# A change to a kernel

A Trainium2 kernel in raw Bass. Each change is traced through the code before it is run; then its result is given, and at the end why.

## The inputs

The reference program's inputs, by name, type and shape:

~~~text
x: float32 [8, 128, 512]
ctx_4096: float32 [8, 128, 512]
fside_Bx32xSxS2_0: float32 [8, 32, 128, 128]
mask_BxSxS2_bk0: bool [8, 128, 128]
L0_attn_up_w: float32 [128, 512]
L0_attn_gate_w: float32 [128, 512]
L0_attn_local_point: float32 [128]
L0_attn_local_approx_output: float32 [512, 128]
L0_attn_fuse_weight: float32 [512, 128, 6]
L0_attn_discount_factor: float32 [6]
L0_attn_ffn_gate_w: float32 [1248, 512]
L0_attn_ffn_up_w: float32 [1248, 512]
L0_attn_ffn_down_w: float32 [512, 1248]
L0_xattn_Wq: float32 [512, 4096]
L0_xattn_Wk: float32 [512, 4096]
L0_xattn_Wv: float32 [512, 4096]
L0_xattn_Wo: float32 [4096, 512]
L0_ffn_W_org: float32 [512, 512]
L0_ffn_lora_down: float32 [8, 512, 64]
L0_ffn_lora_up: float32 [8, 64, 512]
L0_ffn_lora_keys: float32 [8, 128]
L0_ffn_Wq: float32 [128, 512]
L1_attn_qkv_w: float32 [12288, 512]
L1_attn_out_w: float32 [512, 4096]
L1_attn_gate_w: float32 [4096, 512]
L1_attn_norm_w: float32 [4096]
L1_xattn_Wq: float32 [512, 512]
L1_xattn_Wk: float32 [512, 128]
L1_xattn_Wv: float32 [512, 128]
L1_xattn_Wo: float32 [512, 512]
L1_ffn_weight_q3: int8 [8192, 12]
L1_ffn_weight_norm: float32 [8192, 1]
L1_ffn_bias: float32 [512]
~~~

## The kernel

This version passes the check below. Parts that the changes do not touch are left out, as marked.

~~~python
import numpy as np
import concourse.bass as bass
from concourse import mybir
from contextlib import ExitStack
FP32 = mybir.dt.float32
F32R = mybir.dt.float32r
I32 = mybir.dt.int32
U8 = mybir.dt.uint8
ACT = mybir.ActivationFunctionType
ALU = mybir.AluOpType
AX = mybir.AxisListType
P = 128
B, S, D = 8, 128, 512
T = B * S
KC = D // P
HALF = T // 2
HB = B // 2
NSLOT, PIECE = 5, 1024
TAYLOR = 7
FG = 5
FPAD = FG * 256
HG = 16
E, R = 8, 64
KVH, GQ, HD = 8, 4, 16
EPS = 1e-5
MASKED = 1e30
PJ_PER = dict(ln=B, taylor=4, ffn=FG * 8, l0x=HG * 16, l0f=2 * B, l1a=HG * 20, l1xv=4, l1f=4)
# ... lines 28 to 34 stand in the diff
             ("V", 2), ("T", 3), ("F", 3), ("O", 2), ("V", 3), ("F", 4), ("S", 0), ("O", 3), ("F", 5), ("F", 6),
             ("F", 7)]
L1A_STEPS = [("F", 0), ("V", 0), ("F", 1), ("O", 0), ("V", 1), ("F", 2), ("O", 1), ("V", 2), ("F", 3), ("O", 2),
             ("V", 3), ("F", 4), ("O", 3), ("F", 5), ("S", 0), ("F", 6), ("F", 7), ("F", 8), ("F", 9)]
def halves(engine, groups, half, tail=True):
    last = groups - 1
    half((0, 0), None)
    with engine.Fori(0, last) as i:
        half((i, 1), (i, 0))
# ... lines 44 to 47 left out
def starts(order, per):
    at, out = 0, {}
    for name in order:
        out[name] = at
        at += per["ln" if name[:2] == "ln" else name]
    return out
PJ = starts(PJ_ORDER, PJ_PER)
HI = starts(PJ_ORDER, {k: v if k in ("ln", "l1f") else 0 for k, v in PJ_PER.items()})
OU = starts(OU_ORDER, OU_PER)
SC = dict(l0x=0, l1a=HG * B, l1x=2 * HG * B)
# ... lines 58 to 64 stand in the diff
    ffn=[1, 1, 1],
    l0x={3: 1, 4: 1, 0: 1 + FG, 1: 1 + FG},
    l0f={2: 1 + FG, 3: 1 + HG, 4: 1 + HG, 0: 1 + FG + HG, 1: 1 + FG + HG},
    l0f_up=2 + FG,
    l1a={3: 2 + HG, 4: 2 + HG, 0: 2 + FG + HG, 1: 2 + FG + HG, 2: 3 + FG},
    l1x={3: 2 + 2 * HG, 4: 2 + 2 * HG, 0: 2 + FG + 2 * HG, 1: 2 + FG + 2 * HG, 2: 3 + FG + HG},
    l1x_o=3 + 2 * HG,
)
L0X_SLOTS, L0F_SLOTS, L1A_SLOTS = (3, 4, 0, 1), (2, 3, 4, 0, 1), (3, 4, 0, 1, 2)
def build(nc, a):
    ctx = ExitStack()
    with ctx:
# ... lines 77 to 80 left out
        def sem(name):
            return ctx.enter_context(nc.semaphore(name))
        RAW = sb("raw", [P, NSLOT, PIECE])
        WH = sb("w_hi", [P, NSLOT, PIECE], F32R)
        WL = sb("w_lo", [P, NSLOT, PIECE], F32R)
        X = sb("x", [P, B, D])
        XTH = sb("xt_hi", [P, KC, T], F32R)
        XTL = sb("xt_lo", [P, KC, T], F32R)
        with ExitStack() as shared:
            KW = shared.enter_context(nc.sbuf_tensor("keys_whole", [P, 2, T], FP32))
        CH = sb("ctx_hi", [P, KC, T], F32R)
        CL = sb("ctx_lo", [P, KC, T], F32R)
# ... lines 93 to 99 left out
        AH = sb("act_hi", [P, NA], F32R)
# ... lines 101 to 105 left out
        AL = sb("act_lo", [P, NA], F32R)
# ... lines 107 to 117 left out
        PR = sb("probs", [P, 4, 512])
        DT = sb("decay", [P, 256])
        IDN = sb("identity", [P, P])
        BIAS = sb("bias", [P, D])
        Q3 = sb("q3_packed", [P, 4, 16 * 3], I32)
        QN = sb("q3_norm", [P, 4, 16])
# ... lines 124 to 126 left out
        ST = sb("bn_stats", [P, B, 6])
        MV = sb("bn_mean_var", [P, B, 2])
        VE = sb("var_eps", [P, B])
        SD = sb("std", [P, B])
        RS = sb("rstd", [P, B])
        LP = sb("local_point", [P, 1])
        DC = sb("discount", [P, 6])
        CE = sb("coef_exp", [P, 6])
        MX = sb("row_max", [P, 4, 4])
        NM = sb("neg_max", [P, 4, 4])
# ... lines 137 to 140 left out
        KEYS = sb("lora_keys", [P, E])
        with ExitStack() as shared:
            QI = shared.enter_context(nc.sbuf_tensor("q3_int", [P, 4, 64, 3], I32))
        LQ = sb("lora_wq", [P, KC, P])
        SEL = sb("expert_rows", [E, KC, P])
# ... lines 146 to 151 left out
        LCR = sb("lora_coef_rows", [P, KC, B])
        NW = sb("norm_w", [P, 2 * HG])
        ONE = sb("one", [P, 1])
        BM = sb("block_mask", [P, 2])
        SS = sb("mean_sq", [P, B])
        SSD = sb("mean_sq_std", [P, B])
        YR = sb("y_scale", [P, B])
        pj = [psum("pj0"), psum("pj1")]
        sc = [psum("sc0"), psum("sc1")]
# ... lines 161 to 168 stand in the diff
        w_ready = [sem(f"w_ready{s}") for s in range(NSLOT)]
        dve_gate = sem("dve_gate")
        c_in, c_hi, c_ready = [sem("c_in0"), sem("c_in1")], sem("c_hi"), sem("c_ready")
        passed = sem("passed")
        ln_stat, ln_aggr, ln_var, ln_std, ln_rstd, ln_x = (sem(n) for n in
            ("ln_stat", "ln_aggr", "ln_var", "ln_std", "ln_rstd", "ln_x"))
        lt_full, lt_hi, lt_done = sem("lt_full"), sem("lt_hi"), sem("lt_done")
        pj_full, pj_hi, pj_done = sem("pj_full"), sem("pj_hi"), sem("pj_done")
        ou_full, x_done = sem("ou_full"), sem("x_done")
        sc_full, sc_done = sem("sc_full"), sem("sc_done")
        tp_full, tp_done = sem("tp_full"), sem("tp_done")
        pv_full, ct_hi, pv_done = sem("pv_full"), sem("ct_hi"), sem("pv_done")
        ce_ready, ta_d, ta_k, ta_t, ta_hi, ta_lo = (sem(n) for n in
            ("ce_ready", "ta_d", "ta_k", "ta_t", "ta_hi", "ta_lo"))
        ff_sg, ff_hi, ff_lo = (sem(n) for n in ("ff_sg", "ff_hi", "ff_lo"))
        m_ready, fm_ready = sem("m_ready"), [sem("fm_ready0"), sem("fm_ready1")]
        sx_nm, sx_exp, sx_sm, sx_rc, sx_pn = (sem(n) for n in ("sx_nm", "sx_exp", "sx_sm", "sx_rc", "sx_pn"))
        lf_pe, lf_v, lf_a, lf_hi, lf_lo = (sem(n) for n in
            ("lf_pe", "lf_v", "lf_a", "lf_hi", "lf_lo"))
        la_ssq = sem("la_ssq")
        y_zero, la_sg, la_gt, la_sqa, la_gfhi, la_gflo = (
            sem(n) for n in ("y_zero", "la_sg", "la_gt", "la_sqa", "la_gfhi", "la_gflo"))
        la_ss, la_v, la_a, la_y = sem("la_ss"), sem("la_v"), sem("la_a"), sem("la_y")
        pads_zero, pad_ready, on_done = sem("pads_zero"), sem("pad_ready"), sem("on_done")
        kr_full, kr_out, kx_ready, q_full, q_out = (sem(n) for n in ("kr_full", "kr_out", "kx_ready", "q_full", "q_out"))
        gs_full, lx_nm, lx_exp, lx_sum, lx_rc, lx_pn, tn_full, tn_out, pg_full, lx_on = (sem(n) for n in
            ("gs_full", "lx_nm", "lx_exp", "lx_sum", "lx_rc", "lx_pn", "tn_full", "tn_out", "pg_full", "lx_on"))
        dq, w_deq, bias_added = sem("dq"), sem("w_deq"), sem("bias_added")
        def f32(ap):
            return ap.bitcast(FP32)
# ... lines 199 to 221 left out
        SG = PR[:, 0, :]
        def part(t, j):
            return t[:, j // 2, (j % 2) * 256:(j % 2 + 1) * 256]
        def score(j):
            return sc[j // 2][:, (j % 2) * 256:(j % 2 + 1) * 256]
        def turned_probs(j):
            return tp[:, (j % 2) * 256:(j % 2 + 1) * 256]
        def nth(base, i, per, j):
            return i * per + (base + j), (base + j) % 2
        taylor_banks = [[ou[0], ou[1], sc[0], sc[1]], [tp, pv, ou[0], ou[1]]]
        key_banks = [[sc[0], sc[1]], [pv, tp]]
# ... lines 233 to 239 stand in the diff
                if not isinstance(k, int) or k > 0:
                    sp.wait_ge(w_ready[s], k)
                sp.dma_start(RAW[:, s, :], src).then_inc(w_in[s], 16)
            def load_ctx(c):
# ... lines 244 to 255 stand in the diff
                load(s, SLOT["ffn"][s], a["ffn_w"][0, s])
            def load_l0x(i, n):
                s = L0X_SLOTS[n]
                src = a["l0x_w"][i, n] if isinstance(i, int) else a["l0x_w"][bass.ds(i, 1), n].rearrange("a p n -> (a p) n")
                load(s, i + SLOT["l0x"][s], src)
            def load_sides(i):
                for hf in range(2):
                    sp.wait_ge(sx_nm, i * B + (hf + 1) * HB)
                    src = a["side"][i, hf] if isinstance(i, int) else a["side"][bass.ds(i, 1), hf].rearrange("a p n -> (a p) n")
                    sp.dma_start(FS[:, hf].rearrange("p b h s -> p (b h s)"), src).then_inc(fs_in[hf], 16)
            sp.wait_ge(ta_lo, 2 * TAYLOR)
# ... lines 267 to 270 left out
            with sp.Fori(1, FG) as i:
                for s in range(3):
                    load(s, i + SLOT["ffn"][s], a["ffn_w"][bass.ds(i, 1), s].rearrange("a p n -> (a p) n"))
            load_ctx(2)
            load_ctx(3)
            sp.wait_ge(c_ready, KC)
            load(2, SLOT["l0f"][2], a["l0f_w"][0])
            with sp.Fori(0, HG - 1) as i:
# ... lines 279 to 286 left out
            for n in range(1, 5):
                load(L0F_SLOTS[n], SLOT["l0f"][L0F_SLOTS[n]], a["l0f_w"][n])
            load(2, SLOT["l0f_up"], a["l0f_w"][NSLOT])
            with sp.Fori(0, HG) as i:
                for n, s in enumerate(L1A_SLOTS):
                    load(s, i + SLOT["l1a"][s], a["l1a_w"][bass.ds(i, 1), n].rearrange("a p n -> (a p) n"))
                sp.wait_ge(sc_done, i * B + 2 + SC["l1a"])
                sp.dma_start(DT[:], a["decay"][bass.ds(i, 1)].rearrange("a p n -> (a p) n")).then_inc(dt_in, 16)
            for n, s in enumerate((3, 4, 0, 1, 2)):
                load(s, SLOT["l1x"][s], a["l1x_w"][n])
            load(3, SLOT["l1x_o"], a["l1x_w"][NSLOT])
            for b in range(B):
                sp.wait_ge(x_done, OU["l1f"] + b + 1)
                sp.dma_start(a["out"][b], X[:, b, :]).then_inc(out_done, 16)
            sp.wait_ge(out_done, 16 * B)
        @block.gpsimd
        def _(pool):
# ... lines 304 to 307 left out
            def split_lo(s, k):
                pool.wait_ge(w_hi[s], k + 1)
                pool.tensor_tensor(WL[:, s, :], RAW[:, s, :], f32(WH[:, s, :]), ALU.subtract).then_inc(w_ready[s], 1)
            def split(s, k, free=None):
                pool.wait_ge(w_in[s], k * 16 + 16)
                hold(*([free] if free else []))
                pool.tensor_tensor(WH[:, s, :], RAW[:, s, :], ONE[:].broadcast_to((P, PIECE)), ALU.mult).then_inc(w_hi[s], 1)
                pool.wait_ge(w_hi[s], k + 1)
                pool.tensor_tensor(WL[:, s, :], RAW[:, s, :], f32(WH[:, s, :]), ALU.subtract).then_inc(w_ready[s], 1)
            def split_ctx():
                for c in range(KC):
                    src = FSF[:, (c % 2) * T:(c % 2 + 1) * T]
                    pool.wait_ge(c_in[c % 2], 16 * (c // 2 + 1))
                    pool.tensor_tensor(CH[:, c, :], src, ONE[:].broadcast_to((P, T)), ALU.mult).then_inc(c_hi, 1)
# ... lines 322 to 333 stand in the diff
                split(2, i + SLOT["ffn"][2], (ou_full, i * B + OU["ffn"]))
            split_ctx()
            def add_masks(i):
                for hf in range(2):
                    pool.wait_ge(fs_in[hf], i * 16 + 16)
                    for h in range(2):
                        pool.tensor_tensor(FS[:, hf, :, h, :], FS[:, hf, :, h, :], M[:, hf * HB:(hf + 1) * HB, :],
                                           ALU.add).then_inc(fm_ready[hf], 1)
            pool.wait_ge(ln_x, 2 * B)
            split(0, SLOT["l0x"][0], (pj_full, PJ["l0x"]))
            pool.wait_ge(m_ready, 1)
            add_masks(0)
            split(1, SLOT["l0x"][1])
            split(2, SLOT["l0f"][2], (ou_full, OU["l0x"]))
            with pool.Fori(1, HG) as i:
                for s in L0X_SLOTS[:3]:
                    split_lo(s, i + SLOT["l0x"][s])
                add_masks(i)
                split_lo(1, i + SLOT["l0x"][1])
# ... lines 353 to 357 left out
            pool.wait_ge(ln_x, 3 * B)
# ... lines 359 to 361 left out
            split(3, SLOT["l1a"][3], (pj_full, PJ["l0f"] + B))
            split(4, SLOT["l1a"][4], (pj_full, PJ["l0f"] + 2 * B))
            split(0, SLOT["l1a"][0])
            pool.wait_ge(ln_x, 4 * B)
            split(1, SLOT["l1a"][1], (ou_full, OU["l0f"] + B))
            split(2, SLOT["l1a"][2])
# ... lines 368 to 371 left out
            def both_heads(hf):
                at = slice(hf * HB, (hf + 1) * HB)
                pool.wait_ge(la_sqa, (HG - 1) * B + (hf + 1) * HB + 2)
                pool.tensor_tensor(SQ[:, at, 0:S], SQ[:, at, 0:S], SQ[:, at, S:2 * S], ALU.add).then_inc(la_ssq, 1)
# ... lines 376 to 381 left out
            def block_keys(n):
# ... lines 383 to 386 left out
                pool.tensor_tensor(KX[:, n % 2, :].rearrange("p (j s) -> p j s", j=2),
                                   KW[:, part, b * S:(b + 1) * S].unsqueeze(1).broadcast_to((P, 2, S)),
                                   BM[:].unsqueeze(2).broadcast_to((P, 2, S)), ALU.mult).then_inc(kx_ready, 1)
            def pad_values(b):
                if b >= 2:
                    pool.wait_ge(pg_full, 2 * (b - 1))
                for part in range(2):
                    v = V1 + b * P + part * 64
                    dst = pads(b)[:, part * P:(part + 1) * P].rearrange("p (k w) -> p k w", w=2 * HD)
                    pool.tensor_tensor(dst[:, :, part * HD:(part + 1) * HD],
                                       AF[:, v:v + 64].rearrange("p (k w) -> p k w", w=HD),
                                       ONE[:].unsqueeze(2).broadcast_to((P, KG, HD)), ALU.mult).then_inc(pad_ready, 1)
            def normalise(n, g):
                pool.wait_ge(lx_rc, n * KG + g + 1)
                p = PR[:, g, :].rearrange("p (h s) -> p h s", h=GQ)
                pool.tensor_tensor(p, p, RC[:, g * GQ:(g + 1) * GQ].unsqueeze(2).broadcast_to((P, GQ, S)),
                                   ALU.mult).then_inc(lx_pn, 1)
# ... lines 404 to 409 left out
            pool.wait_ge(pj_done, PJ["l1xv"] + 4)
# ... lines 411 to 422 left out
        def _(pe):
# ... lines 424 to 428 left out
            def pj_free(n):
                if not isinstance(n, int) or n >= 2:
                    pe.wait_ge(pj_done, n - 1)
# ... lines 432 to 434 left out
            def layer_norm(l):
                turn(l, range(B))
            def turn(l, batches):
                for b in batches:
                    n = PJ[f"ln{l}"] + b
                    pe.wait_ge(ln_x, B * l + b + 1)
                    pj_free(n)
                    for c in range(KC):
                        last = pe.transpose(pj[n % 2][:, c * P:(c + 1) * P], PR[:, b % 2, c * P:(c + 1) * P], IDN[:])
                    last.then_inc(pj_full, 1)
            def turn_rows(l, batches):
                for b in batches:
                    pe.wait_ge(ln_x, B * l + b + 1)
                    if LT[l] + b >= 2:
                        pe.wait_ge(lt_done, LT[l] + b - 1)
                    for c in range(KC):
                        last = pe.transpose(sc[b % 2][:, c * P:(c + 1) * P], PR[:, 2 + b % 2, c * P:(c + 1) * P], IDN[:])
                    last.then_inc(lt_full, 1)
            def project(fill, w, x, width=512):
                n, bank = fill
                pj_free(n)
                for c in range(KC):
                    last = mm3(pj[bank][:, 0:width], w(c), x(c), c == 0, c == KC - 1)
                last.then_inc(pj_full, 1)
            def both(ts, f):
                return tuple(f(t) for t in ts)
            XT, C, W, A = (XTH, XTL), (CH, CL), (WH, WL), (AH, AL)
            def wide(x, hf):
                return lambda c: both(x, lambda t: t[:, c, hf * HALF:(hf + 1) * HALF])
            def rows(x, b):
                return lambda c: both(x, lambda t: t[:, c, b * S:(b + 1) * S])
            def wcols(s, j, cols=256, width=P):
                return lambda c: both(W, lambda t: wslot(t, s, cols)[:, c, j * width:(j + 1) * width])
            def wrows(s):
# ... lines 469 to 480 stand in the diff
                        ready(1 + m // 2, 0)
                    pe.wait_ge(ta_lo, hf * TAYLOR + m + 1)
                    for b in range(HB):
                        if hf and m == 0 and b >= 2:
                            pe.wait_ge(x_done, b - 1)
                        w = both(W, lambda t: t[:, 1 + m // 2, (m % 2) * 512:(m % 2 + 1) * 512])
                        x = both(A, lambda t: grp(t, m)[:, b * S:(b + 1) * S])
                        last = mm3(taylor_banks[hf][b][:], x, w, m == 0, m == TAYLOR - 1)
                        if m == TAYLOR - 1:
                            last.then_inc(ou_full, 1)
                    if m < TAYLOR - 1:
                        last.then_inc(ta_used, 1)
# ... lines 493 to 495 left out
            def ffn_step(now, before, kind, n):
                if kind == "F" and now:
                    i, hf = now
                    s, j = n % 2, n // 2
                    if hf == 0 and j == 0:
                        ready(s, i + SLOT["ffn"][s])
                    project(nth(PJ["ffn"], i, 8, hf * 4 + n), wcols(s, j), wide(XT, hf))
                if kind == "O" and before:
                    i, hf = before
                    m, bank = nth(OU["ffn"], i, B, hf * HB + n)
                    if n == 0:
                        if hf == 0:
                            ready(2, i + SLOT["ffn"][2])
                        pe.wait_ge(ff_lo, i * 4 + (2 * hf + 2))
                    ou_free(m)
                    for j in range(2):
                        last = mm3(ou[bank][:], both(A, lambda t: grp(t, 2 * hf + j)[:, n * S:(n + 1) * S]),
                                   wcols(2, 0, 512, 512)(j), j == 0, j == 1)
                    last.then_inc(ou_full, 1)
# ... lines 515 to 526 left out
            def l0x_step(now, before, kind, n):
                if now if kind in "FS" else before:
# ... lines 529 to 533 left out
                    if kind == "F" and n < 4:
                        s, x = ((3, XT), (4, C))[n // 2]
# ... lines 536 to 546 left out
                    elif kind == "S":
                        pe.wait_ge(pj_done, i * 16 + (PJ["l0x"] + hf * 8 + 4))
# ... lines 549 to 563 left out
                    elif kind == "V":
                        if n == 0:
                            pe.wait_ge(pj_done, i * 16 + (PJ["l0x"] + hf * 8 + 8))
# ... lines 567 to 572 left out
                    else:
# ... lines 574 to 581 left out
                        last.then_inc(ou_full, 1)
# ... lines 583 to 585 left out
            def base(b):
# ... lines 587 to 594 left out
                last.then_inc(pj_full, 1)
# ... lines 596 to 601 left out
            def up(hf, b):
# ... lines 603 to 612 left out
                last.then_inc(ou_full, 1)
# ... lines 614 to 766 left out
            def queries(hf, c):
# ... lines 768 to 775 left out
                if n in (4, 5):
                    pe.wait_ge(x_done, OU["l1x"] + n - 2)
# ... lines 778 to 783 left out
            def scores(n):
# ... lines 785 to 789 left out
                else:
                    pe.wait_ge(pj_done, PJ["ln4"] + B)
                for h in range(2):
                    for g in range(KG):
                        r = slice(32 * g, 32 * g + 32)
                        at = (2 * part + h) * HALF + b % HB * S
# ... lines 796 to 810 left out
            def values(n):
# ... lines 812 to 818 left out
                for g in range(KG):
                    at = part * P + 32 * g
# ... lines 821 to 823 left out
            def output(b):
                pe.wait_ge(on_done, b + 1)
                pe.wait_ge(x_done, OU["l1x"] + b)
# ... lines 827 to 833 left out
                last.then_inc(ou_full, 1)
            def product(b):
                bank = (b + 1) % 2
                pe.wait_ge(pj_done, PJ["ln5"] + b + 1)
                if b:
                    pe.wait_ge(x_done, OU["l1f"] + b - 1)
# ... lines 840 to 843 left out
                last.then_inc(ou_full, 1)
            def turned_weights(c):
# ... lines 846 to 852 left out
                last.then_inc(pj_full, 1)
            pe.wait_ge(pj_done, PJ["ln4"] + HB)
            for s in WQ_SLOTS:
                ready(s, SLOT["l1x"][s])
# ... lines 857 to 887 left out
        def _(act):
            def hi(fill, dst, src, scale=1.0):
                act.wait_ge(pj_full, fill[0] + 1)
                act.activation(dst, src, ACT.Copy, scale=scale).then_inc(pj_hi, 1)
            def layer_norm(l):
                deviation(l)
                turned(l, range(B))
            def deviation(l):
                act.wait_ge(ln_var, LNV[l] + 1)
                act.activation(SD[:], VE[:], ACT.Sqrt).then_inc(ln_std, 1)
            def half_deviation(l, hf):
                at = slice(hf * HB, (hf + 1) * HB)
                act.wait_ge(ln_var, LNV[l] + hf + 1)
                act.activation(SD[:, at], VE[:, at], ACT.Sqrt).then_inc(ln_std, 1)
            def rows_hi(l, batches):
                for b in batches:
                    act.wait_ge(lt_full, LT[l] + b + 1)
                    act.activation(XTH[:, :, b * S:(b + 1) * S], sc[b % 2][:].rearrange("p (c s) -> p c s", c=KC),
                                   ACT.Copy).then_inc(lt_hi, 1)
            def turned(l, batches):
                for b in batches:
                    n, bank = nth(PJ[f"ln{l}"], 0, 0, b)
                    hi((n, bank), XTH[:, :, b * S:(b + 1) * S], pj[bank][:].rearrange("p (c s) -> p c s", c=KC))
            def weight_hi(s, k):
# ... lines 912 to 920 stand in the diff
                        act.wait_ge(*((ta_used, m + 1) if m < TAYLOR - 1 else (ou_full, OU["taylor"] + HB)))
                    act.wait_ge(ta_t, hf * TAYLOR + m + 1)
                    act.activation(grp(AH, m), TY[3 * (m % 2)], ACT.Copy,
                                   scale=CE[:, m - 1:m] if m else 1.0).then_inc(ta_hi, 1)
            def ffn_half(now, before):
                for kind, f in FFN_STEPS:
                    if kind == "F" and now:
                        i, hf = now
                        j = f // 2
                        n, bank = nth(PJ["ffn"], i, 8, hf * 4 + f)
                        if f % 2 == 0:
                            act.wait_ge(pj_full, n + 1)
                            act.wait_ge(pj_done, n)
                            act.activation(SG, pj[bank][:], ACT.Sigmoid).then_inc(ff_sg, 1)
                        else:
                            act.wait_ge(pj_done, n + 1)
                            if j == 0:
                                act.wait_ge(ou_full, i * B + (OU["ffn"] + hf * HB - HB))
                            act.activation(grp(AH, 2 * hf + j), HF[j], ACT.Copy).then_inc(ff_hi, 1)
            halves(act, FG, ffn_half, tail=False)
            half_deviation(1, 0)
            rows_hi(1, range(HB))
            half_deviation(1, 1)
            act.wait_ge(pj_done, PJ["l0x"])
# ... lines 945 to 949 left out
            def l0x_step(now, before, kind, n):
                if now if kind in "FS" else before:
# ... lines 952 to 956 left out
                    def exps(j):
                        act.wait_ge(sx_nm, i * B + (hf * HB + j + 9))
                        for h in range(2):
                            p = part(PR, j)[:, h * S:(h + 1) * S]
                            last = act.activation(p, p, ACT.Exp, bias=NM[:, j, h:h + 1], accum_out=SU[:, j, h:h + 1])
                        last.then_inc(sx_exp, 1)
                    if kind == "F":
                        fill = nth(PJ["l0x"], i, 16, hf * 8 + n)
                        bank = pj[fill[1]]
                        act.wait_ge(pj_full, fill[0] + 1)
                        if n < 4:
                            act.activation(QK[:, n, :], bank[:], ACT.Copy, scale=S ** -0.5 if n < 2 else 1.0).then_inc(pj_done, 1)
                        else:
                            act.activation(VT[:, n - 4, :], bank[:, 0:256], ACT.Copy).then_inc(pj_done, 1)
                        if n in (6, 7):
                            exps(n - 4)
                        if hf and n in (1, 3, 7):
                            slot = {1: 3, 3: 4, 7: 0}[n]
                            weight_hi(slot, i + (SLOT["l0x"][slot] + 1))
                    elif kind == "O":
                        if hf and n == 3:
                            act.wait_ge(ou_full, t + (OU["l0x"] + 1))
                            weight_hi(1, i + (SLOT["l0x"][1] + 1))
# ... lines 980 to 982 left out
                    elif kind == "T":
                        act.wait_ge(tp_full, t + 1)
                        act.activation(TA[:, n % 2, :], turned_probs(n), ACT.Copy).then_inc(tp_done, 1)
                    else:
                        act.wait_ge(pv_full, t + 1)
                        act.wait_ge(ou_full, t + OU["l0x"])
                        act.activation(tile_b(AH), pv[:, 0:256], ACT.Copy).then_inc(ct_hi, 1)
# ... lines 990 to 1010 left out
            act.wait_ge(pj_full, PJ["l0f"] + B)
            weight_hi(2, SLOT["l0f_up"])
            for hf in range(2):
                for e in range(KC):
                    n, bank = nth(PJ["l0f"], 0, 0, B + hf * 4 + e)
                    act.wait_ge(pj_done, n + 1)
                    act.activation(grp(AH, 4 * hf + e), TY[bank], ACT.Copy).then_inc(lf_hi, 1)
# ... lines 1018 to 1026 left out
            def l1a_step(now, before, kind, n):
                if now if kind in "FS" else before:
# ... lines 1029 to 1033 left out
                    if kind == "O":
                        if hf and n == 3:
                            act.wait_ge(ou_full, t + (OU["l1a"] + 1))
                            weight_hi(2, i + (SLOT["l1a"][2] + 1))
                    elif kind == "F":
                        m, bank = nth(PJ["l1a"], i, 20, hf * 10 + n)
                        act.wait_ge(pj_full, m + 1)
                        if n in (4, 5):
                            if not isinstance(i, int) or i or hf:
                                act.wait_ge(la_gt, i * B + hf * HB)
                            act.activation(G[:, n - 4, :], pj[bank][:], ACT.Sigmoid).then_inc(la_sg, 1)
                        else:
                            x = n if n < 4 else n - 2
                            w = 512 if n < 4 else 256
                            act.activation(F[:, x % 2, 0:w], pj[bank][:, 0:w], ACT.Sigmoid).then_inc(la_sg, 1)
# ... lines 1049 to 1051 left out
                    elif kind == "V":
                        bank = n % 2
                        act.wait_ge(la_gt, t + 1)
                        act.wait_ge(ou_full, t + OU["l1a"])
                        act.activation(tile_b(AH), GT[bank], ACT.Copy).then_inc(la_gfhi, 1)
# ... lines 1057 to 1059 left out
            def scale_std(hf):
                act.wait_ge(la_v, 2 * hf + 1)
                at = slice(hf * HB, (hf + 1) * HB)
# ... lines 1063 to 1097 left out
            def exps(n, g):
# ... lines 1099 to 1102 left out
                for h in range(GQ):
                    last = act.activation(PR[:, g, h * S:(h + 1) * S], score_banks[g][:, h * S:(h + 1) * S], ACT.Exp,
                                          bias=NM[:, g, h:h + 1])
# ... lines 1106 to 1161 left out
        def _(dve):
            def lo(fill, hi_at, dst, src, hi_part, scale=None):
                dve.wait_ge(pj_hi, hi_at + 1)
                if scale is None:
                    dve.tensor_tensor(dst, src, f32(hi_part), ALU.subtract).then_inc(pj_done, 1)
                else:
                    dve.scalar_tensor_tensor(dst, src, scale, f32(hi_part), ALU.mult, ALU.subtract).then_inc(pj_done, 1)
            def add_output(n, bank, dst):
                dve.wait_ge(ou_full, n + 1)
# ... lines 1171 to 1173 left out
            def add_last(n, bank, b):
                add_output(n, bank, X[:, b, :])
                dve.wait_ge(x_done, n + 1)
                dve.bn_stats(ST[:, b, :], X[:, b, :]).then_inc(ln_stat, 1)
            def layer_norm(l):
                if l:
                    dve.wait_ge(x_done, OU["l1f"])
                if l == 0:
                    for b in range(B):
                        dve.bn_stats(ST[:, b, :], X[:, b, :]).then_inc(ln_stat, 1)
                deviation(l)
                normed(l)
            def deviation(l):
                dve.wait_ge(ln_stat, B * (l + 1))
# ... lines 1188 to 1190 left out
                dve.wait_ge(ln_aggr, LNV[l] + 1)
                dve.tensor_scalar(VE[:], MV[:, :, 1], EPS, None, ALU.add).then_inc(ln_var, 1)
            def normed(l, between=None):
                dve.wait_ge(ln_std, LNV[l] + 1)
                dve.reciprocal(RS[:], SD[:]).then_inc(ln_rstd, 1)
                dve.wait_ge(ln_rstd, LNV[l] + 1)
                def turned(b):
                    n, bank = nth(PJ[f"ln{l}"], 0, 0, b)
                    at = (slice(None), slice(None), slice(b * S, (b + 1) * S))
                    lo((n, bank), HI[f"ln{l}"] + b, XTL[at], pj[bank][:].rearrange("p (c s) -> p c s", c=KC), XTH[at])
                for b in range(B):
                    if b >= 2:
                        dve.wait_ge(pj_full, PJ[f"ln{l}"] + b - 1)
                    dve.tensor_scalar(PR[:, b % 2, :], X[:, b, :], MV[:, b, 0:1], RS[:, b:b + 1],
                                      ALU.subtract, ALU.mult).then_inc(ln_x, 1)
# ... lines 1206 to 1211 left out
            def half_deviation(l, hf):
                dve.wait_ge(ln_stat, B * l + (hf + 1) * HB)
                for b in range(hf * HB, (hf + 1) * HB):
                    last = dve.bn_aggr(MV[:, b, :], ST[:, b, :])
                last.then_inc(ln_aggr, 1)
                dve.wait_ge(ln_aggr, LNV[l] + hf + 1)
                at = slice(hf * HB, (hf + 1) * HB)
                dve.tensor_scalar(VE[:, at], MV[:, at, 1], EPS, None, ALU.add).then_inc(ln_var, 1)
            def half_rstd(l, hf):
                at = slice(hf * HB, (hf + 1) * HB)
                dve.wait_ge(ln_std, LNV[l] + hf + 1)
                dve.reciprocal(RS[:, at], SD[:, at]).then_inc(ln_rstd, 1)
                dve.wait_ge(ln_rstd, LNV[l] + hf + 1)
            def row(l, b):
                if b >= 2:
                    dve.wait_ge(lt_full, LT[l] + b - 1)
                dve.tensor_scalar(PR[:, 2 + b % 2, :], X[:, b, :], MV[:, b, 0:1], RS[:, b:b + 1],
                                  ALU.subtract, ALU.mult).then_inc(ln_x, 1)
            def row_lo(l, b):
                at = (slice(None), slice(None), slice(b * S, (b + 1) * S))
                turned = sc[b % 2][:].rearrange("p (c s) -> p c s", c=KC)
                dve.wait_ge(lt_hi, LT[l] + b + 1)
                last = dve.tensor_tensor(XTL[at], turned, f32(XTH[at]), ALU.subtract)
                if l == 2:
                    last = dve.tensor_reduce(XM[:, :, b], turned, axis=AX.X, op=ALU.add)
# ... lines 1237 to 1241 left out
            def widen():
                dve.tensor_copy(QI[:], Q3[:].bitcast(U8).rearrange("p o (n k) -> p o n k", k=3)).then_inc(dq, 1)
                norm = QN[:].rearrange("p o g -> p (o g)")
# ... lines 1245 to 1259 left out
            def dequantise(part):
                n = part * 512
                at = slice(n, n + 512)
                g = slice(n // 32, n // 32 + 16)
                norm = QN[:].rearrange("p o g -> p (o g)")
                wg = W3[:, at].rearrange("p (g n) -> p g n", n=32)
                if part == 0:
                    dve.wait_ge(dq, FIELD_END[8])
                dve.tensor_scalar(W3[:, at], W8[:, at], 1.0 / 7.0, None, ALU.mult).then_inc(w_deq, 1)
                dve.wait_ge(w_deq, 3 * part + 1)
                dve.tensor_tensor(wg, wg, QN2[:, g].unsqueeze(2).broadcast_to((P, 16, 32)), ALU.mult).then_inc(w_deq, 1)
                dve.wait_ge(w_deq, 3 * part + 2)
                dve.tensor_tensor(wg, wg, norm[:, g].unsqueeze(2).broadcast_to((P, 16, 32)), ALU.subtract).then_inc(w_deq, 1)
            dve.sem_inc(sc_done, 2)
            dve.sem_inc(tp_done, 2)
# ... lines 1275 to 1283 stand in the diff
                    xb = X[:, hf * HB + b, :]
# ... lines 1285 to 1294 stand in the diff
                dve.tensor_scalar(delta, pj[1 - bank0][:], LP[:], None, ALU.subtract).then_inc(ta_d, 1)
                dve.wait_ge(ta_d, hf + 1)
# ... lines 1297 to 1302 stand in the diff
                    if m + 1 < TAYLOR:
                        src, dst = TY[3 * (m % 2)], TY[3 * ((m + 1) % 2)]
                        dve.wait_ge(ta_t, hf * TAYLOR + m + 1)
                        if hf * TAYLOR + m:
                            dve.wait_ge(ta_lo, hf * TAYLOR + m)
                        if m + 1 == 5:
                            dve.tensor_tensor(dst, src, delta, ALU.mult).then_inc(ta_k, 1)
                            dve.wait_ge(ta_k, hf + 1)
                            dve.tensor_tensor(dst, dst, keep, ALU.mult).then_inc(ta_t, 1)
                        else:
                            dve.tensor_tensor(dst, src, delta, ALU.mult).then_inc(ta_t, 1)
                    dve.wait_ge(ta_hi, hf * TAYLOR + m + 1)
                    if m:
                        dve.scalar_tensor_tensor(grp(AL, m), TY[3 * (m % 2)], CE[:, m - 1:m], f32(grp(AH, m)),
                                                 ALU.mult, ALU.subtract).then_inc(ta_lo, 1)
                    else:
                        dve.tensor_tensor(grp(AL, m), TY[0], f32(grp(AH, m)), ALU.subtract).then_inc(ta_lo, 1)
                if hf:
                    taylor_outputs(1)
            def ffn_half(now, before):
                def chunk_lo(i, hf, j):
                    dve.wait_ge(ff_hi, i * 4 + (2 * hf + j + 1))
                    g = 2 * hf + j
                    dve.tensor_tensor(grp(AL, g), HF[j], f32(grp(AH, g)), ALU.subtract).then_inc(ff_lo, 1)
                for kind, f in FFN_STEPS:
                    if kind == "F" and now:
                        i, hf = now
                        j = f // 2
                        n, bank = nth(PJ["ffn"], i, 8, hf * 4 + f)
                        if f % 2 == 0:
                            dve.wait_ge(ff_sg, i * 4 + (2 * hf + j + 1))
                            dve.wait_ge(pj_done, n)
                            dve.tensor_tensor(HF[j], pj[bank][:], SG, ALU.mult).then_inc(pj_done, 1)
                            if j:
                                chunk_lo(i, hf, 0)
                        else:
                            dve.wait_ge(pj_full, n + 1)
                            dve.wait_ge(pj_done, n)
                            dve.tensor_tensor(HF[j], HF[j], pj[bank][:], ALU.mult).then_inc(pj_done, 1)
# ... lines 1342 to 1347 left out
            def ffn_output(i, hf, f):
                m, bank = nth(OU["ffn"], i, B, hf * HB + f)
                (add_last if isinstance(i, int) and i == FG - 1 else add_output_b)(m, bank, hf * HB + f)
            halves(dve, FG, ffn_half, tail=False)
            half_deviation(1, 0)
            ffn_output(FG - 1, 1, 0)
            half_rstd(1, 0)
# ... lines 1355 to 1369 left out
            dve.wait_ge(mask_in, 16)
            dve.tensor_scalar(MF, MI[:].bitcast(U8).rearrange("p b s -> p (b s)"), -1.0, MASKED,
                              ALU.add, ALU.mult).then_inc(m_ready, 1)
# ... lines 1373 to 1381 left out
            def l0x_step(now, before, kind, n):
                def biased_max(i, hf, j):
# ... lines 1384 to 1394 left out
                    dve.tensor_scalar(NM[:, j, 0:2], MX[:, j, 0:2], -1.0, MASKED / 10,
                                      ALU.mult, ALU.min).then_inc(sx_nm, 1)
                def normalise(i, hf, j):
# ... lines 1398 to 1404 left out
                    dve.tensor_tensor(p, p, RC[:, 0:2].unsqueeze(2).broadcast_to((P, 2, S)), ALU.mult).then_inc(sx_pn, 1)
                if now if kind in "FS" else before:
# ... lines 1407 to 1421 left out
                    elif kind == "V":
                        dve.wait_ge(ct_hi, t + 1)
                        dve.tensor_tensor(tile_b(AL), pv[:, 0:256], f32(tile_b(AH)), ALU.subtract).then_inc(pv_done, 1)
# ... lines 1425 to 1430 left out
            def add_base(b):
                n, bank = nth(PJ["l0f"], 0, 0, b)
                dve.wait_ge(pj_full, n + 1)
                dve.wait_ge(pj_done, n)
                dve.tensor_tensor(X[:, b, :], X[:, b, :], pj[bank][:], ALU.add).then_inc(pj_done, 1)
# ... lines 1436 to 1583 left out
            def mean_square(hf):
                at = slice(hf * HB, (hf + 1) * HB)
                dve.wait_ge(la_ss, hf + 1)
                dve.tensor_scalar(SS[:, at], tp[:, at], 1.0 / (2 * HG * P), EPS, ALU.mult, ALU.add).then_inc(la_v, 1)
            def scaled(hf):
                at = slice(hf * HB, (hf + 1) * HB)
# ... lines 1590 to 1613 left out
            def turn_lo(l, b):
                n, bank = nth(PJ[f"ln{l}"], 0, 0, b)
                at = (slice(None), slice(None), slice(b * S, (b + 1) * S))
# ... lines 1617 to 1652 left out
            def row_sums(n, g):
                t = n * KG + g
                at = slice(g * GQ, (g + 1) * GQ)
# ... lines 1656 to 1660 left out
            def heads(b):
                dve.wait_ge(lx_on, b + 1)
                at = slice(ON1, ON1 + 512)
# ... lines 1664 to 1745 left out
def kernel(**inputs):
# ... lines 1747 to 1764 left out
    ffn = np.stack([in_cols(fp[0]), in_cols(fp[1]), out_rows(fp[2])], 1)
    X0 = "L0_xattn_"
    l0x = np.stack([in_cols(g[X0 + n].T) for n in ("Wq", "Wk", "Wv")] + [out_rows(g[X0 + "Wo"])], 1)
# ... lines 1768 to 1789 left out
    arrays = dict(
        x=g["x"], ctx_t=g["ctx_4096"].reshape(T, KC, P).transpose(1, 2, 0), side=side,
        mask=g["mask_BxSxS2_bk0"].view(np.int32).transpose(1, 0, 2),
        taylor_w=tw, ffn_w=ffn, l0x_w=l0x, l0f_w=l0f, l1a_w=l1a, l1x_w=l1x,
        identity=np.eye(P, dtype=np.float32), local_point=g[L0 + "local_point"].reshape(P, 1),
        discount=np.broadcast_to(g[L0 + "discount_factor"], (P, 6)),
        bias=np.broadcast_to(g["L1_ffn_bias"], (P, D)), lora_keys=g[F0 + "lora_keys"].T,
        lora_wq=blocks(g[F0 + "Wq"].T), expert_rows=experts.reshape(E, KC, P),
        norm_w=g[L1 + "norm_w"].reshape(2 * HG, P).T, one=np.ones((P, 1), np.float32),
# ... lines 1799 to 1811 left out
~~~

## The check

Each version is built for the chip and then run in the instruction-level simulator with its race detector on. The run must end, and the outputs must be finite and agree with the reference within bounds. A version can fail by a data race, a semaphore race, a deadlock, NaN or inf, wrong values, a read of memory that it has not written, or a refusal by the build. The simulator fills memory that was never written with NaN and refuses most reads of bytes that still belong to an earlier tile. The race detector takes semaphore waits and drains, with what follows from them, as order. Queue order serves between TensorE's matmuls and transposes, except in the row-tile case below; on another engine it does not order a compute instruction's write after an earlier compute instruction's read, whatever the distance. It also counts as data races, when nothing orders them, two engines on one PSUM bank and 32-partition quadrant, reads included; two matmuls from different row tiles of one tiling mode into one bank and quadrant; and two Pool instructions in which different Q7 cores both read or both write the same 16 partitions, the cores being counted from each operand's start partition. A wait on an engine's compute instruction covers its earlier compute instructions. Most reads of SBUF or PSUM bytes last written under another tensor's name are refused, padding included.

## Change 1, to the kernel above

~~~diff
--- before.py
+++ after.py
@@ -28,7 +28,7 @@
 PJ_ORDER = ["ln0", "taylor", "ffn", "l0x", "l0f", "l1a", "l1xv", "ln4", "l1f", "ln5"]
 OU_PER = dict(taylor=B, ffn=FG * B, l0x=HG * B, l0f=B, l1a=HG * B, l1x=B, l1f=B)
 OU_ORDER = ["taylor", "ffn", "l0x", "l0f", "l1a", "l1x", "l1f"]
-CONSTS_IN = ["identity", "local_point", "discount", "bias", "lora_keys", "lora_wq", "expert_rows", "norm_w",
+CONSTS_IN = ["local_point", "discount", "bias", "lora_keys", "lora_wq", "expert_rows", "norm_w",
              "one", "block_mask", "q3", "q3_norm"]
 FFN_STEPS = [("F", 0), ("F", 1), ("O", 0), ("F", 2), ("O", 1), ("F", 3), ("O", 2), ("O", 3)]
 L0X_STEPS = [("T", 0), ("F", 0), ("V", 0), ("T", 1), ("F", 1), ("O", 0), ("V", 1), ("T", 2), ("F", 2), ("O", 1),
@@ -58,7 +58,8 @@
 PV = dict(l0x=0, l1a=HG * B)
 KG = 4
 NG = B * KVH // KG
-LNV = [0, 1, 3, 5, 7, 9]
+LNV = [0, 2, 4, 6, 8, 10]
+LN0_FILL, TAYLOR_FILL = [0, 1, 2, 3, 6, 7, 8, 9], [4, 5, 10, 11]
 LT = [None, 0, B, 2 * B]
 SLOT = dict(
     taylor=[0] * 5,
@@ -161,8 +162,8 @@
         tp = psum("tp")
         pv = psum("pv")
         ou = [psum("ou0"), psum("ou1")]
-        consts_in, x_in, fs_in, mask_in = sem("consts_in"), sem("x_in"), [sem("fs_in0"), sem("fs_in1")], sem("mask_in")
-        dt_in, out_done = sem("dt_in"), sem("out_done")
+        consts_in, x_in, fs_in, mask_in = sem("consts_in"), [sem("x_in0"), sem("x_in1")], [sem("fs_in0"), sem("fs_in1")], sem("mask_in")
+        dt_in, out_done, identity_in = sem("dt_in"), sem("out_done"), sem("identity_in")
         w_in = [sem(f"w_in{s}") for s in range(NSLOT)]
         ta_used = sem("ta_used")
         w_hi = [sem(f"w_hi{s}") for s in range(NSLOT)]
@@ -233,7 +234,7 @@
         score_banks, turn_banks = [sc[0], sc[1], pj[0], pj[1]], [tp, ou[1]]
         query_banks = [ou[0], ou[1], pv, ou[0]]
         block = ctx.enter_context(nc.Block())
-        CONSTS = [IDN[:], LP[:], DC[:], BIAS[:], KEYS[:], LQ[:], SEL[:], NW[:], ONE[:], BM[:], Q3[:], QN[:]]
+        CONSTS = [LP[:], DC[:], BIAS[:], KEYS[:], LQ[:], SEL[:], NW[:], ONE[:], BM[:], Q3[:], QN[:]]
         @block.sync
         def _(sp):
             def load(s, k, src):
@@ -244,12 +245,16 @@
                 if c >= 2:
                     sp.wait_ge(c_ready, c - 1)
                 sp.dma_start(FSF[:, (c % 2) * T:(c % 2 + 1) * T], a["ctx_t"][c]).then_inc(c_in[c % 2], 16)
-            for n in range(2):
+            def load_x(n):
                 sp.dma_start(X[:, n * HB:(n + 1) * HB, :],
-                             a["x"][n * HB:(n + 1) * HB].rearrange("b p d -> p b d")).then_inc(x_in, 16)
+                             a["x"][n * HB:(n + 1) * HB].rearrange("b p d -> p b d")).then_inc(x_in[n], 16)
+            sp.dma_start(IDN[:], a["identity"]).then_inc(identity_in, 16)
+            load_x(0)
+            load(0, 0, a["taylor_w"][0])
+            load_x(1)
             for dst, name in zip(CONSTS, CONSTS_IN):
                 sp.dma_start(dst, a[name]).then_inc(consts_in, 16)
-            for s in range(NSLOT):
+            for s in range(1, NSLOT):
                 load(s, 0, a["taylor_w"][s])
             sp.dma_start(MI[:], a["mask"]).then_inc(mask_in, 16)
             for s in range(3):
@@ -322,12 +327,14 @@
                     pool.wait_ge(c_hi, c + 1)
                     pool.tensor_tensor(CL[:, c, :], src, f32(CH[:, c, :]), ALU.subtract).then_inc(c_ready, 1)
             pool.wait_ge(consts_in, 16 * len(CONSTS))
-            for s in range(NSLOT):
+            pool.wait_ge(ln_x, B)
+            for s in range(1, NSLOT):
                 split(s, 0)
-            for s in range(3):
-                split(s, SLOT["ffn"][s], (ou_full, OU["taylor"] + B) if s else (pj_full, PJ["taylor"] + 4))
-            for s in L0X_SLOTS[:2]:
-                split(s, SLOT["l0x"][s])
+            split(0, SLOT["ffn"][0], (pj_full, PJ["taylor"] + 4))
+            for s in range(1, 3):
+                split(s, SLOT["ffn"][s], (ta_used, TAYLOR - 1 + 2 * s))
+            split(3, SLOT["l0x"][3], (ta_used, 2 * (TAYLOR - 1)))
+            split(4, SLOT["l0x"][4], (ou_full, OU["taylor"] + B))
             with pool.Fori(1, FG) as i:
                 split(0, i + SLOT["ffn"][0], (pj_full, i * 8 + (PJ["ffn"] - 1)))
                 split(1, i + SLOT["ffn"][1], (pj_full, i * 8 + PJ["ffn"]))
@@ -469,12 +476,23 @@
                 return lambda c: both(W, lambda t: wpair(t, s, c, 512))
             def ready(s, k):
                 pe.wait_ge(w_ready[s], k + 1)
+            def fill0(k):
+                return PJ["ln0"] + k, k % 2
+            pe.wait_ge(identity_in, 16)
+            for hf in range(2):
+                for b in range(hf * HB, (hf + 1) * HB):
+                    n, bank = fill0(LN0_FILL[b])
+                    pe.wait_ge(ln_x, b + 1)
+                    pj_free(n)
+                    for c in range(KC):
+                        last = pe.transpose(pj[bank][:, c * P:(c + 1) * P], PR[:, b % 4, c * P:(c + 1) * P], IDN[:])
+                    last.then_inc(pj_full, 1)
+                if hf == 0:
+                    ready(0, 0)
+                pe.wait_ge(pj_done, PJ["ln0"] + LN0_FILL[hf * HB + HB - 1] + 1)
+                for j in range(2):
+                    project(fill0(TAYLOR_FILL[2 * hf + j]), wcols(0, j), wide(XT, hf))
             pe.wait_ge(consts_in, 16 * len(CONSTS))
-            layer_norm(0)
-            ready(0, 0)
-            for hf in range(2):
-                for j in range(2):
-                    project(nth(PJ["taylor"], 0, 0, 2 * hf + j), wcols(0, j), wide(XT, hf))
             for hf in range(2):
                 for m in range(TAYLOR):
                     if hf == 0 and m % 2 == 0:
@@ -912,9 +930,18 @@
                 act.wait_ge(w_in[s], k * 16 + 16)
                 act.wait_ge(w_hi[s], k)
                 act.activation(WH[:, s, :], RAW[:, s, :], ACT.Copy).then_inc(w_hi[s], 1)
+            def rows0_hi(hf):
+                for b in range(hf * HB, (hf + 1) * HB):
+                    n = PJ["ln0"] + LN0_FILL[b]
+                    hi((n, n % 2), XTH[:, :, b * S:(b + 1) * S], pj[n % 2][:].rearrange("p (c s) -> p c s", c=KC))
+            half_deviation(0, 0)
+            act.wait_ge(w_in[0], 16)
+            act.activation(WH[:, 0, :], RAW[:, 0, :], ACT.Copy).then_inc(w_hi[0], 1)
+            rows0_hi(0)
+            half_deviation(0, 1)
             act.wait_ge(consts_in, 16 * len(CONSTS))
             act.activation(CE[:], DC[:], ACT.Exp, scale=-1.0).then_inc(ce_ready, 1)
-            layer_norm(0)
+            rows0_hi(1)
             for hf in range(2):
                 for m in range(TAYLOR):
                     if hf:
@@ -1275,9 +1302,32 @@
             dve.sem_inc(pv_done, 1)
             dve.sem_inc(sx_nm, B)
             dve.sem_inc(la_sqa, 2)
-            dve.wait_ge(x_in, 32)
-            dve.wait_ge(ce_ready, 1)
-            layer_norm(0)
+            def rows0_stats(hf):
+                dve.wait_ge(x_in[hf], 16)
+                for b in range(hf * HB, (hf + 1) * HB):
+                    dve.bn_stats(ST[:, b, :], X[:, b, :]).then_inc(ln_stat, 1)
+                half_deviation(0, hf)
+            def row0(b):
+                dve.tensor_scalar(PR[:, b % 4, :], X[:, b, :], MV[:, b, 0:1], RS[:, b:b + 1],
+                                  ALU.subtract, ALU.mult).then_inc(ln_x, 1)
+            def row0_lo(b):
+                n = PJ["ln0"] + LN0_FILL[b]
+                at = (slice(None), slice(None), slice(b * S, (b + 1) * S))
+                lo((n, n % 2), HI["ln0"] + b, XTL[at], pj[n % 2][:].rearrange("p (c s) -> p c s", c=KC), XTH[at])
+            rows0_stats(0)
+            half_rstd(0, 0)
+            for b in range(HB):
+                row0(b)
+                if b:
+                    row0_lo(b - 1)
+            row0_lo(HB - 1)
+            dve.wait_ge(w_hi[0], 1)
+            dve.tensor_tensor(WL[:, 0, :], RAW[:, 0, :], f32(WH[:, 0, :]), ALU.subtract).then_inc(w_ready[0], 1)
+            rows0_stats(1)
+            half_rstd(0, 1)
+            for b in range(HB, B):
+                dve.wait_ge(pj_full, PJ["ln0"] + LN0_FILL[b - HB] + 1)
+                row0(b)
             def taylor_outputs(hf):
                 for b in range(HB):
                     dve.wait_ge(ou_full, OU["taylor"] + hf * HB + b + 1)
@@ -1285,10 +1335,13 @@
                     dve.tensor_tensor(xb, xb, taylor_banks[hf][b][:], ALU.add).then_inc(x_done, 1)
             for hf in range(2):
                 up, delta, keep = TY[0], TY[1], TY[2]
-                n0, bank0 = nth(PJ["taylor"], 0, 0, 2 * hf)
+                n0 = PJ["ln0"] + TAYLOR_FILL[2 * hf]
+                bank0 = n0 % 2
                 dve.wait_ge(pj_full, n0 + 1)
                 if hf:
                     dve.wait_ge(ta_lo, TAYLOR)
+                else:
+                    dve.wait_ge(consts_in, 16 * len(CONSTS))
                 dve.tensor_copy(up, pj[bank0][:]).then_inc(ta_t, 1)
                 dve.wait_ge(pj_full, n0 + 2)
                 dve.wait_ge(ta_t, hf * TAYLOR + 1)
@@ -1297,6 +1350,10 @@
                 dve.tensor_scalar(keep, delta, -2.5, None, ALU.is_ge).then_inc(pj_done, 1)
                 dve.wait_ge(pj_done, n0 + 1)
                 dve.scalar_tensor_tensor(keep, delta, 2.5, keep, ALU.is_le, ALU.mult).then_inc(pj_done, 1)
+                if hf == 0:
+                    for b in range(HB, B):
+                        row0_lo(b)
+                    dve.wait_ge(ce_ready, 1)
                 if hf:
                     taylor_outputs(0)
                 for m in range(TAYLOR):
~~~

### Trace

1. Hunks in order.
 - `CONSTS_IN` and `CONSTS` lose the identity (12 to 11 entries).
 - `LNV` becomes [0,2,4,6,8,10]. `LN0_FILL` and `TAYLOR_FILL` renumber pj fills 0 to 11.
 - `x_in` splits in two and `identity_in` is new.
 - SP reorders its loads: identity, X half 0, slot 0, X half 1, constants, slots 1 to 4.
 - Pool waits for `ln_x` 8, drops the slot 0 Taylor split, and takes new release counts on slots 1 to 4.
 - PE interleaves transposes and Taylor projections, reading `PR[:, b % 4]`.
 - ACT works by halves and writes `WH[:, 0]`.
 - DVE works by halves, writes `WL[:, 0]`, and moves `row0_lo(4..7)` and the `ce_ready` wait into Taylor half 0.

2. Constants. The names run local_point, discount, bias, lora_keys, lora_wq, expert_rows, norm_w, one, block_mask, q3, q3_norm. The tiles run LP, DC, BIAS, KEYS, LQ, SEL, NW, ONE, BM, Q3, QN. Both hold 11 and pair up, and the printed waits use `len(CONSTS)`, now 176. IDN is covered by `pe.wait_ge(identity_in, 16)` before the first transpose. LP is first read by DVE after its new `consts_in` wait, and DC by ACT after its own.

3. `LNV`. Layer 0 now increments `ln_aggr`, `ln_var`, `ln_std` and `ln_rstd` twice each, and `half_deviation(0, hf)` waits for 1 and 2. Layer 1 starts at 2 and waits for 3 and 4. The old differences after layer 0 were all 2 and remain 2, so only the shift by one enters. `ln_stat` goes 4 then 8, matching `B * l + (hf + 1) * HB`.

4. DVE and PE, first half.
 - DVE issues row0(0), row0(1), lo(0), row0(2), lo(1), row0(3), lo(2), lo(3).
 - PE fill 2 needs `pj_done` 1, from lo(0), which precedes row0(2). Fill 3 needs 2, from lo(1), which precedes row0(3).
 - lo(b) needs `pj_hi` b+1. ACT gives it after `pj_full` b+1, once its slot 0 copy is done. That copy needs only `w_in[0]` 16, a load with k = 0 and no wait.
 - No cycle appears.

5. Slot 0. ACT writes `WH[:, 0]` and raises `w_hi[0]` to 1. DVE waits for it, writes WL and raises `w_ready[0]` to 1. Can SP overwrite RAW under ACT's read? `load(0, 1)` waits for `w_ready[0]` 1, which follows `w_hi[0]` 1, so both reads are over. Pool's next split has k = 1: `w_in[0]` 32, `pj_full` 12, then `w_hi[0]` 2. Its increments follow the earlier ones through SP and PE, so neither wait can be met by a different increment. `pj_full` 12 is the last projection reading slot 0.

6. First projections. PE waits for `pj_done` `LN0_FILL[3] + 1` = 4, so XTH and XTL columns 0 to 511 are written: each lo follows its hi. Fills 4 and 5 use banks 0 and 1, both drained at 4.

7. Rows 4 to 7 in PR. Row 4 overwrites slot 0 after `pj_full` 1, row 5 slot 1 after 2, row 6 after 3, row 7 after 4. Each count is the transpose that read that slot. X half 1 is covered by `x_in[1]`, MV by `ln_aggr` 2 and RS by `ln_rstd` 2.

8. Taylor half 0 on DVE.
 - n0 = 4, bank0 = 0. The copy reads bank 0 and is waited for by `ta_t` 1. `delta` reads bank 1 and is waited for by `ta_d` 1. The two keeps raise `pj_done` to 5 and 6.
 - PE fill 6 (bank 0) waits for 5, fill 7 (bank 1) for 6. Both bank reads precede those counts, so neither a PSUM race nor a bank collision remains.
 - Fill 8 waits for 7 and fill 9 for 8, from row0_lo(4) and row0_lo(5).
 - ACT's hi for fills 6 to 9 waits for `pj_full` 7 to 10 and raises `pj_hi` to 5 to 8. `HI["ln0"]` is 0, so the lo waits match.
 - After lo(7), `pj_done` is 10, which equals PE's wait `LN0_FILL[7] + 1`. Fills 10 and 11 follow.

9. Does DVE block before the fills PE needs? In Taylor half 0, before lo(4), its waits on work outside DVE are only for `pj_full` 5 and 6 and the constants. `ce_ready` comes from ACT before rows0_hi(1) and depends on constants and `half_deviation(0, 1)`, whose `ln_var` 2 is already issued. This closes. Half 1 has n0 = 10, bank 0, needs `pj_full` 11 and 12 and raises `pj_done` to 11 and 12. The FFN starts at fill 12, with the totals unchanged.

10. CE on ACT: written by ACT, then read by ACT as a pointer `scale`. The Trainium skill's VectorE page says a ScalarE accumulator output used as the next op's `scale` operand with no semaphore is read stale. The first read of CE as `scale` is m = 1, behind `ta_t` 2. DVE issues that increment after `dve.wait_ge(ce_ready, 1)`, so the write is complete. `ta_t` 1 comes before that wait, but m = 0 uses scale 1.0. DVE's own CE reads also follow it.

11. `keep`. The second keep write has no direct wait before the m+1 = 5 read. Later `ta_t` waits on the same engine cover it, since a wait on an engine's compute instruction covers its earlier compute instructions.

12. Pool releases. PE raises `ta_used` six times per half.
 - In half 1, slot 1 (m = 0, 1) ends at 8, slot 2 (m = 2, 3) at 10 and slot 3 (m = 4, 5) at 12. Slot 4 (m = 6) ends with `ou_full` 8.
 - The new waits are 6 + 2 = 8, 6 + 4 = 10, 12 and 8: exact.
 - The increment sits on the last matmul of each m.
 - Pool's `ln_x` 8 needs nothing from Pool, because slot 0 comes from ACT and DVE. PE's `ready(1, 0)` is met later, after `ln_x` 8.
 - The body of `hold` is left out; the new calls pass it the same form of pair.

13. X writes. `taylor_outputs` writes X after row0 and bn_stats read it. The bn_stats reads are waited for by `ln_stat`. The row0 reads precede `ou_full` through `ln_x` and PE. The halves of X are disjoint for the DMAs.

14. PR afterwards. ACT writes SG in PR slot 0 only after an FFN `pj_full` of 13 or more, past the row 4 transpose at 7. Layer 1's rows go to slots 2 and 3, last read by fills 8 and 9. DVE has passed `pj_hi` 8, which ACT gives only after `pj_full` 10.

15. Where TY lies is left out. Its writes in half 0 now happen while rows 4 to 7 wait in PR and XT half 1 is unfilled; aliasing would matter. The only printed hint is SP's `sp.wait_ge(ta_lo, 2 * TAYLOR)` ahead of the context loads, which suggests the side area. It stays a residual doubt.

16. Weighing: no fault appears in the printed lines. The riskiest new access is PE's fill 6 over bank 0 after the Taylor copy, closed by `pj_free(6)` waiting for `pj_done` 5 behind DVE's `ta_t` and `ta_d` waits. ACT's read of CE comes next, closed by the `ce_ready` wait ahead of `ta_t` 2. The forecast is a pass.

Verdict before the run: it passes the check (chance of passing: 86 in 100).

### Result

The version passed the check. It also gave the right result on a Trainium2 chip.

## Why change 1 passed

A near version failed with a data race:

~~~text
RaceCondition: Single-core race (core 0)
READ(xt_hi) without proper synchronization with prior op WRITE(xt_hi) which is Activation instruction #12, but this READ is only synchronized with Activation instructions through #11.
Prior Instruction I-4841 : ACT Activation wait:S[pj_full]>=10 out=[dt.float32r@xt_hi_set+896:[[4096, 128], [1024, 4], [1, 128]]] in=[dt.float32@pj1_set:[[512, 128], [1, 512]], 0, 1, 0] func=ActivationFunctionType.Copy  update:S[pj_hi]++1
[cut]
~~~

From that version to this one:

~~~diff
--- before.py
+++ after.py
@@ -334,6 +334,6 @@
             for s in range(1, 3):
                 split(s, SLOT["ffn"][s], (ta_used, TAYLOR - 1 + 2 * s))
-            for s in L0X_SLOTS[:2]:
-                split(s, SLOT["l0x"][s])
+            split(3, SLOT["l0x"][3], (ta_used, 2 * (TAYLOR - 1)))
+            split(4, SLOT["l0x"][4], (ou_full, OU["taylor"] + B))
             with pool.Fori(1, FG) as i:
                 split(0, i + SLOT["ffn"][0], (pj_full, i * 8 + (PJ["ffn"] - 1)))
@@ -490,4 +490,5 @@
                 if hf == 0:
                     ready(0, 0)
+                pe.wait_ge(pj_done, PJ["ln0"] + LN0_FILL[hf * HB + HB - 1] + 1)
                 for j in range(2):
                     project(fill0(TAYLOR_FILL[2 * hf + j]), wcols(0, j), wide(XT, hf))
~~~

The easiest place to break is PE's read of `XTH` and `XTL` in the half 1 projection. Fill 10 reads columns 512 to 1023, whose last rows (b = 7) come from fill 9. `project` calls `pj_free(10)`, which waits only for `pj_done` 9, that is `row0_lo(6)`. The added `pe.wait_ge(pj_done, ... + 1)` asks for 10, so `row0_lo(7)` is done, and through its `pj_hi` 8 wait ACT's write too.

The near version's message fits: the write is at `xt_hi_set+896`, which is 7 * 128, from `pj1`, after `pj_full` 10. ACT instruction 12 is the hi copy of b = 7, and the reader was covered only through 11, the copy of b = 6. In half 0, `ready(0, 0)` already covered b = 3, because DVE raises `w_ready[0]` after `row0_lo(3)`.

In the kernel before the change, eight transposes came first. Fill 8 read only the first half of the rows, and fill 10's wait for 9 already lay beyond fill 7, so `pj_free` was enough.

The deciding rule is from the check: between two engines it takes only semaphore waits and drains, with what follows from them, as order.

The trace in hindsight. The forecast was right. Step 8 decided it: `pj_done` 10 before the half 1 projections. Step 16 ranked bank 0 reuse and CE above this wait, the one the near version lacked. Step 12's counts 8, 10, 12 and `ou_full` 8 recount correctly, and also cover the slots 3 and 4 that the near version split with no release wait; the message does not name that pair. Step 12 left the body of `hold` open and step 15 the place of TY; the passing run and the correct chip result show no harm from either.

To carry over. When fills of a shared bank ring are renumbered so that a consumer follows its producers at once, check that the ring's free wait, which lags by two fills, also covers the last producer's data; if not, wait for that data explicitly.
